# A change to a kernel

A Trainium2 kernel in raw Bass. Each change is traced through the code before it is run; then its result is given, and at the end why.

## The inputs

From the reference program:

~~~python
kernel_name = 'mk_gnn_resnorm_d2_gnn_r32_9b8321'
~~~

The reference program's inputs, by name, type and shape:

~~~text
x: float32 [3125, 128]
src: int32 [103125]
dst: int32 [103125]
edge_type_8: int32 [103125]
edge_weight: float32 [103125]
L0_gnn_conv_w: float32 [3, 128, 128]
L0_gnn_conv_b: float32 [3, 128]
L0_gnn_lin_w: float32 [128, 512]
L0_gnn_lin_b: float32 [128]
L1_gnn_bases: float32 [4, 128, 128]
L1_gnn_w_comp: float32 [8, 4]
~~~

## The kernel

This version passes the check below. Parts that the changes do not touch are left out, as marked.

~~~python
import concourse.bass as bass
from concourse import mybir
from contextlib import ExitStack
def build_program(nc, x, src, dst, etype, eweight, conv_w, conv_b, lin_w, lin_b, bases, w_comp, out):
    fp32, bf16 = mybir.dt.float32, mybir.dt.bfloat16
    i32, u32 = mybir.dt.int32, mybir.dt.uint32
    ALU = mybir.AluOpType
    ACT = mybir.ActivationFunctionType
    AX = mybir.AxisListType
    ds = bass.ds
    P = 128
    N, D = x.shape
    E = src.shape[0]
    LAYERS = conv_w.shape[0]
    RELS, NB = w_comp.shape
    BLK = 125
    NBLK = N // BLK
    ROWL = E // BLK
    TILES = -(-E // P)
    TPB = 33
    NCHK = -(-TILES // TPB)
    LTILES = TILES - TPB * (NCHK - 1)
    LNODES = N - P * (NCHK - 1)
    PADN = 4095
    assert N == NBLK * BLK and E == ROWL * BLK and 0 < LNODES <= P
    BW = 5
    QW = BW * NBLK
    WIN = 256
    WUSE = WIN - 1
    UB = 5
    NBUK = UB * P
    SSTEP = 165
    NSMP = E // SSTEP // BLK
    GRP = 4
    GN = GRP * BW
    NGRP = -(-(N // BW) // GRP)
    CH = 480
    GPC = CH // GN
    NCH = -(-N // CH)
    LASTG = NGRP - GPC * (NCH - 1)
    CW = [CH] * (NCH - 1) + [N - CH * (NCH - 1)]
    SW = [CH] * (NCH - 1) + [LASTG * GN]
    COFF = [CH * NBLK * c for c in range(NCH)]
    ADJ = COFF[-1] + NBLK * SW[-1]
    UBT = 4
    NUB = -(-NBLK // UBT)
    WN = 48
    WBACK = 21
    LO = [P * j // TPB - WBACK for j in range(TPB)]
    MAGIC = 12582912.0
    EPS = 1e-5
    BIG = 6 * P
    TAILR = TILES - BIG
    LEFT = E - (TILES - 1) * P
    ctx = ExitStack()
    with ctx:
        def sb(name, shape, dt):
            return ctx.enter_context(nc.sbuf_tensor(name, shape, dt))
        def sem(name):
            return ctx.enter_context(nc.semaphore(name))
        arena = sb("arena", [P, ADJ], bf16)
# ... lines 62 to 81 left out
        def carve(byte, cols, dt, size):
            return arena[:, byte // 2:(byte + cols * size) // 2].bitcast(dt)
# ... lines 84 to 89 left out
        EW = UB * WIN
# ... lines 91 to 96 left out
        RAW = 7 * P
# ... lines 98 to 108 left out
        SLOTS = 4
# ... lines 110 to 116 left out
        OHC = 2 * P * GRP * 2
# ... lines 118 to 122 left out
        RB = CH * NBLK * 2
        h_old = [carve(RB * l, N, fp32, 4) for l in range(LAYERS)]
        basesS = carve(12544, NB * D, fp32, 4).rearrange("p (b d) -> p b d", b=NB)
        srcI = carve(14592, TILES, u32, 4)
        dl = carve(17920, TILES, fp32, 4)
# ... lines 128 to 130 left out
        coef = carve(2 * RB + 12800, TILES * NB, fp32, 4).rearrange("p (t b) -> p t b", b=NB)
# ... lines 132 to 135 left out
        aggf = carve(4 * RB + 16896, NB * P, fp32, 4).rearrange("p (b n) -> p b n", b=NB)
        bnst = carve(4 * RB + 18944, UBT * 8, fp32, 4).rearrange("p (t s) -> p t s", t=UBT)
        mv = carve(4 * RB + 19072, NBLK * 2, fp32, 4).rearrange("p (t s) -> p t s", s=2)
        rstd = carve(4 * RB + 19328, NBLK, fp32, 4)
        iota_w = carve(4 * RB + 19456, WN, fp32, 4)
        shift = carve(4 * RB + 20224, NBLK, fp32, 4)
        iota_wf = carve(4 * RB + 19712, P, fp32, 4)
        ystage = carve(4 * RB + 20480, 2 * D, fp32, 4).rearrange("p (s d) -> p s d", s=2)
        fst = carve(4 * RB + 21504, 16, fp32, 4)
        idxg = carve(4 * RB + 21632, TPB, u32, 4)
        x1r = carve(2 * RB, NCHK * D, fp32, 4).rearrange("p (s d) -> p s d", s=NCHK)
        gat = carve(5 * RB, TPB * D, fp32, 4).rearrange("p (j d) -> p j d", j=TPB)
        MS = 3
        mov = carve(5 * RB + 17408, MS * NB * WN, fp32, 4).rearrange("p (s b w) -> p s b w", s=MS, b=NB)
        zeros = arena[:, (5 * RB + 20480) // 2:(5 * RB + 20480) // 2 + 512]
        H4 = 12544
        g_h = [carve(H4 * l, N, fp32, 4) for l in range(LAYERS)]
        g_hs = carve(H4 * 3, N, fp32, 4)
        g_iota = carve(H4 * 4, N, fp32, 4)
        g_hot = carve(H4 * 5, N, fp32, 4)
        G0 = H4 * 6
        g_dst, g_src, g_w, g_ty = [carve(G0 + 3328 * a, TILES, dt, 4) for a, dt in enumerate((fp32, u32, fp32, fp32))]
        g_relw = carve(G0 + 4 * 3328, TILES, fp32, 4)
        g_coef = carve(G0 + 5 * 3328, TILES * NB, fp32, 4).rearrange("p (t b) -> p t b", b=NB)
        g_xb = carve(G0 + 33280, NBLK * D, fp32, 4).rearrange("p (s d) -> p s d", s=NBLK)
        g_tab = carve(G0 + 46080, NBLK * D, fp32, 4).rearrange("p (s d) -> p s d", s=NBLK)
        g_rows = carve(G0 + 58880, D, fp32, 4)
# ... lines 163 to 170 left out
        table_d = nc.dram_tensor("table_scratch", [N, D], fp32, kind="Internal").ap()
        dinv_d = nc.dram_tensor("dinv_scratch", [NBUK * BW], fp32, kind="Internal").ap()
        edge_d = [nc.dram_tensor(f"edge_scratch{a}", [P, TILES], dt, kind="Internal").ap()
                  for a, dt in enumerate((fp32, u32, fp32, fp32, fp32))]
        h_d = [nc.dram_tensor(f"h_scratch{l}", [P, N], fp32, kind="Internal").ap() for l in range(LAYERS)]
        x1_d = nc.dram_tensor("x1_scratch", [N, D], fp32, kind="Internal").ap()
        ps = ctx.enter_context(nc.psum_tensor("ps", [P, 8, 512], fp32))
# ... lines 178 to 212 left out
        s_agg = sem("aggregated")
        s_rd = sem("aggregate_read")
        s_exp = sem("exp_ready")
        s_h = sem("h_ready")
        s_hs = sem("h_stored")
        s_back = [sem(f"reloaded{r}") for r in range(6)]
        s_xb = sem("x_plus_bias")
        s_lin = sem("lin_ready")
        s_var = sem("variance_ready")
        s_std = sem("std_ready")
        s_shift = sem("shift_ready")
        s_x1 = sem("x1_ready")
        s_x1d = sem("x1_stored")
        s_x1r = sem("x1_rows_loaded")
        s_iw = sem("places_in_psum")
        s_pad = sem("edge_tail_padded")
        s_idx = sem("indices_ready")
        s_g = [sem(f"gathered{g}") for g in range(3)]
        s_m = sem("moving_ready")
        s_mu = sem("tile_done")
        s_zero = sem("zeros_made")
        s_fold = sem("chunk_folded")
        s_af = sem("chunk_sum_ready")
        s_fin = sem("chunk_transformed")
        s_fv = sem("chunk_variance")
        s_fs = sem("chunk_std")
        s_y = sem("chunk_normalised")
        s_out = sem("chunk_stored")
        s_flag = sem("flag_ready")
        s_vch = sem("dve_chain")
        s_ach = sem("act_chain")
        s_pch = sem("pool_chain")
# ... lines 245 to 257 left out
        e_exp = sem("g_exp_ready")
        e_h = sem("g_h_ready")
        e_lin = sem("g_product_ready")
        e_lc = sem("g_product_taken")
        e_var = sem("g_variance_ready")
        e_std = sem("g_std_ready")
        e_x1 = sem("g_x1_ready")
        e_x1d = sem("g_x1_stored")
        e_agg = sem("g_aggregate_copied")
        e_y = sem("g_result_ready")
        e_out = sem("g_result_stored")
        e_nop = sem("g_wait_taken")
        GG = TPB // 3
        NJ = 2 + 8 + NCH + 6
        def cover(j):
            need = min(N, (j + 1) * UBT * BLK)
            return -(-need // CH)
        def blocks_of(j):
            return range(UBT * j, min(NBLK, UBT * (j + 1)))
        def agg_bank(l, c):
            return c % 3 if l == 0 else c % 5
        block = ctx.enter_context(nc.Block())
        GC = UBT * BLK
        GW = [min(N, GC * (c + 1)) - GC * c for c in range(NUB)]
        PASSES = 1 + LAYERS + NB
        def general_sp(sp):
            sp.wait_ge(s_x1d, 16 * NUB)
            sp.wait_ge(s_zero, 3)
            sp.dma_start(hT[:, :], h_d[0]).then_inc(e_ld, 16)
            for t, a in ((g_dst, 4), (g_src, 1), (g_w, 3), (g_ty, 2)):
                sp.dma_start(t[:, :], edge_d[a]).then_inc(e_ld, 16)
            sp.dma_start(g_bases[:, :, :], bases.rearrange("b i o -> i b o")).then_inc(e_ld, 16)
            sp.dma_start(g_linb[:, :], lin_b.rearrange("(o d) -> o d", o=1).broadcast_to([P, D])).then_inc(e_ld, 16)
            sp.dma_start(g_xb[0:BLK], x.rearrange("(s p) d -> p s d", p=BLK)).then_inc(e_ld, 16)
            for l in range(LAYERS):
# ... lines 293 to 298 left out
            sp.wait_ge(e_out, 16)
        def general_pool(pool):
            pool.wait_ge(s_x1d, 16 * NUB)
            nc.gpsimd.iota(g_iota[:, :], pattern=[[1, N]], base=0, channel_multiplier=0, allow_small_or_imprecise_dtypes=True).then_inc(e_io, 1)
            nc.gpsimd.memset(g_rows[:, :], 1.0).then_inc(e_io, 1)
            nc.gpsimd.memset(g_zero[:, :], 0.0).then_inc(e_io, 1)
            nc.gpsimd.memset(g_nop[:, :], 0.0).then_inc(e_nop, 1)
            for p in range(1, PASSES):
                table = table_d if p <= LAYERS else x1_d
                if p <= LAYERS:
                    pool.wait_ge(e_td, 16 * p)
                else:
                    pool.wait_ge(e_x1d, 16)
                with pool.Fori(0, TILES) as t:
                    pool.wait_ge(e_idx, t + (TILES * (p - 1) + 1))
                    pool.wait_ge(e_nop, t + (TILES * (p - 1) + 1))
                    nc.gpsimd.tensor_tensor(g_nop[:, 0:1], epst[:, 0:1], epst[:, 0:1], ALU.add).then_inc(e_nop, 1)
                    nc.gpsimd.indirect_dma_start(out=g_rows[:, :], out_offset=None, in_=table,
                                                 in_offset=bass.IndirectOffsetOnAxis(ap=g_idx1[:, 0:1], axis=0)).then_inc(e_ga[p - 1], 16)
        def general_act(act):
            act.wait_ge(e_mm, TILES + 1)
            for c in range(NUB):
                ins = nc.scalar.activation(dinv_all[:, GC * c:GC * c + GW[c]], ps[:, c, 0:GW[c]], ACT.Sqrt, bias=onesf[:, 0:1])
                ins.then_inc(e_sq, 1)
            for l in range(LAYERS):
                for c in range(NUB):
                    act.wait_ge(e_min, NUB * l + c + 1)
                    nc.scalar.activation(work[:, 1, 0:GW[c]], work[:, 1, 0:GW[c]], ACT.Exp).then_inc(e_exp, 1)
            for r in range(2):
                act.wait_ge(e_var, r + 1)
                nc.scalar.activation(g_std[0:BLK, 0:NBLK], g_mv[0:BLK, :, 1], ACT.Sqrt, bias=epst[0:BLK, 0:1]).then_inc(e_std, 1)
        def general_dve(dve, link):
            V = nc.vector
# ... lines 332 to 341 left out
            def onehots(p):
                with dve.Fori(0, TILES) as t:
                    dve.wait_ge(e_mm, t + ((TILES + 1) * p + 1))
                    if p > 0:
                        V.tensor_copy(g_idx1[:, 0:1], g_src[:, ds(t, 1)]).then_inc(e_idx, 1)
                    if p <= LAYERS:
                        V.tensor_scalar(g_hot[:, :], g_iota[:, :], g_dst[:, ds(t, 1)], None, ALU.is_equal).then_inc(e_hot, 1)
                    else:
                        co = g_coef[:, ds(t, 1), p - 1 - LAYERS]
                        V.tensor_scalar(g_hot[:, :], g_iota[:, :], g_dst[:, ds(t, 1)], co, ALU.is_equal, ALU.mult).then_inc(e_hot, 1)
                dve.wait_ge(e_mm, (TILES + 1) * (p + 1))
# ... lines 353 to 378 left out
            def take(n, j, into):
                b0, nb = blocks_of(j)[0], len(blocks_of(j))
                dve.wait_ge(e_lin, NUB * n + j + 1)
                o = into[0:BLK, b0:b0 + nb, :]
                V.tensor_tensor(o, ps[0:BLK, 7, 0:nb * D].rearrange("p (s d) -> p s d", d=D), o, ALU.add).then_inc(e_lc, 1)
            def norm(r, v):
                for s in range(NBLK):
                    link(V.bn_stats(g_bn[0:BLK, 0:6], v[0:BLK, s, :]))
                    ins = V.bn_aggr(g_mv[0:BLK, s, :], g_bn[0:BLK, 0:6])
                    ins.then_inc(e_var, 1) if s == NBLK - 1 else link(ins)
                dve.wait_ge(e_std, r + 1)
                link(V.reciprocal(g_std[0:BLK, 0:NBLK], g_std[0:BLK, 0:NBLK]))
                for s in range(NBLK):
                    ins = V.tensor_scalar(v[0:BLK, s, :], v[0:BLK, s, :], g_mv[0:BLK, s, 0:1], g_std[0:BLK, s:s + 1], ALU.subtract, ALU.mult)
                    ins.then_inc((e_x1, e_y)[r], 1) if s == NBLK - 1 else link(ins)
# ... lines 394 to 409 left out
        def general_pe(pe):
            T = nc.tensor
            pe.wait_ge(e_io, 3)
            pe.wait_ge(e_ld, 16 * 8)
            def tiles(p):
                with pe.Fori(0, TILES) as t:
                    if p > 0:
                        pe.wait_ge(e_ga[p - 1], t * 16 + 16)
                    pe.wait_ge(e_hot, t + (TILES * p + 1))
                    for c in range(NUB):
                        last = T.matmul(ps[:, c, 0:GW[c]], g_rows[:, :], g_hot[:, GC * c:GC * c + GW[c]],
                                        start=False, stop=False, skip_group_check=True)
                    last.then_inc(e_mm, 1)
            def clear():
                for c in range(NUB):
                    last = T.matmul(ps[:, c, 0:GW[c]], g_zero[:, :], g_iota[:, 0:GW[c]],
                                    start=True, stop=False, skip_group_check=True)
                last.then_inc(e_mm, 1)
# ... lines 428 to 466 left out
        def _(sp):
# ... lines 468 to 495 left out
            sp.dma_start(srcI[:, :], edge_d[1]).then_inc(s_back[0], 16)
            sp.dma_start(dl[:, :], edge_d[0]).then_inc(s_back[0], 16)
            sp.dma_start(basesS[:, :, :], bases.rearrange("b i o -> i b o")).then_inc(s_back[0], 16)
            sp.dma_start(wE[:, :], edge_d[3]).then_inc(s_back[1], 16)
            sp.dma_start(tyE[:, :], edge_d[2]).then_inc(s_back[1], 16)
            sp.dma_start(linbB[:, :], lin_b.rearrange("(o d) -> o d", o=1).broadcast_to([P, D])).then_inc(s_back[1], 16)
            for l in range(1, LAYERS):
                sp.wait_ge(s_h, NCH * l)
# ... lines 504 to 510 left out
            FULL = P * (NCHK - 1)
# ... lines 512 to 514 left out
            with sp.If(covered == 1):
                sp.wait_ge(s_x1d, 16 * NUB)
                sp.dma_start(x1r[:, 0:NCHK - 1, :], x1_d[0:FULL, :].rearrange("(s p) d -> p s d", p=P)).then_inc(s_x1r, 16)
                sp.dma_start(x1r[0:LNODES, NCHK - 1, :], x1_d[FULL:N, :]).then_inc(s_x1r, 16)
                with sp.Fori(0, NCHK - 1) as c:
                    sp.wait_ge(s_y, c + 1)
                    sp.dma_start(out_v[ds(c, 1), :, :].rearrange("s p d -> (s p) d"), ystage[:, 0, :]).then_inc(s_out, 16)
                sp.wait_ge(s_y, NCHK)
                sp.dma_start(out[FULL:N, :], ystage[0:LNODES, 0, :]).then_inc(s_out, 16)
                sp.wait_ge(s_out, 16 * NCHK)
            with sp.Else():
                general_sp(sp)
        @block.gpsimd
        def _(pool):
            for a in range(4):
                nc.gpsimd.memset(raws[a][:, 6, :], PADN if a == 0 else 0).then_inc(s_pad, 1)
            nc.gpsimd.iota(thr[:, :], pattern=[[BW, NBUK]], base=0, channel_multiplier=0, allow_small_or_imprecise_dtypes=True).then_inc(s_iota, 1)
            nc.gpsimd.iota(thr_g[:, :], pattern=[[BW * P, UB]], base=0, channel_multiplier=BW, allow_small_or_imprecise_dtypes=True).then_inc(s_iota, 1)
            nc.gpsimd.iota(iota_f[:, :], pattern=[[1, P]], base=0, channel_multiplier=-1, allow_small_or_imprecise_dtypes=True).then_inc(s_iota, 1)
            nc.gpsimd.iota(iota_v[:, :, :], pattern=[[1, P], [0, 2]], base=0, channel_multiplier=0, allow_small_or_imprecise_dtypes=True).then_inc(s_iota, 1)
            nc.gpsimd.iota(baseT[:, :], pattern=[[P, TILES]], base=0, channel_multiplier=0, allow_small_or_imprecise_dtypes=True).then_inc(s_iota, 1)
            nc.gpsimd.memset(ones[:, :], 1.0).then_inc(s_const, 1)
            nc.gpsimd.memset(onesf[:, :], 1.0).then_inc(s_const, 1)
# ... lines 538 to 541 left out
            edges_of = [a.rearrange("(n o) -> n o", o=1) for a in (dst, src)]
            pool.wait_ge(s_idxs, 1)
            for b in range(UB):
                nc.gpsimd.indirect_dma_start(out=swin[:, b, :], out_offset=None, in_=edges_of[0],
                                             in_offset=bass.IndirectOffsetOnAxis(ap=idx_s[:, b:b + 1], axis=0)).then_inc(s_swin, 16)
            pool.wait_ge(s_idxw, 1)
            for b in range(UB):
                for a, win in enumerate((dwin, ewin)):
                    nc.gpsimd.indirect_dma_start(out=win[:, b, 0:WUSE], out_offset=None, in_=edges_of[a],
                                                 in_offset=bass.IndirectOffsetOnAxis(ap=idx_w[:, b:b + 1], axis=0)).then_inc(s_bwin, 16)
            for t in range(NUB + 1):
                if t < NUB:
                    b0, nb = blocks_of(t)[0], len(blocks_of(t))
                    pool.wait_ge(s_hi, t + 1)
                    wk = work[0:BLK, t % 3, 0:nb * D].rearrange("p (s d) -> p s d", d=D)
                    nc.gpsimd.tensor_tensor(wk, wk, u[0:BLK, b0:b0 + nb, 0, :], ALU.subtract).then_inc(s_r1, 1)
                if t >= 1:
                    b0, nb = blocks_of(t - 1)[0], len(blocks_of(t - 1))
                    pool.wait_ge(s_mid, t)
                    wk = work[0:BLK, (t - 1) % 3, 0:nb * D].rearrange("p (s d) -> p s d", d=D)
                    nc.gpsimd.tensor_tensor(u[0:BLK, b0:b0 + nb, 2, :], wk, u[0:BLK, b0:b0 + nb, 1, :], ALU.subtract).then_inc(s_u, 1)
            pool.wait_ge(s_agg, NCH * (LAYERS - 1) + 5)
            nc.gpsimd.iota(iota_w[:, :], pattern=[[1, WN]], base=0, channel_multiplier=0, allow_small_or_imprecise_dtypes=True).then_inc(s_zero, 1)
            nc.gpsimd.memset(carry[:, :], 0.0).then_inc(s_zero, 1)
            pool.wait_ge(s_agg, NCH * (LAYERS - 1) + 6)
            nc.gpsimd.memset(zeros[:, :], 0.0).then_inc(s_zero, 1)
            pool.wait_ge(s_flag, 1)
            covered = pool.value_load(flag[0:1, 0:1], min_val=0, max_val=1)
            with pool.If(covered == 1):
                def gathers(c, first, count=TPB):
                    for g in range(-(-count // GG)):
                        pool.wait_ge(s_idx, 3 * c + g + 1)
                        if not first:
                            pool.wait_ge(s_mu, TPB * c - TPB + GG * (g + 1))
                        pool.wait_ge(s_x1d, 16 * NUB)
                        if not first or g:
                            pool.wait_ge(s_pch, c * 3 + g)
                        nc.gpsimd.tensor_tensor(fst[:, 12:13], epst[:, 0:1], epst[:, 0:1], ALU.add).then_inc(s_pch, 1)
                        for j in range(GG * g, min(count, GG * (g + 1))):
                            nc.gpsimd.indirect_dma_start(out=gat[:, j, :], out_offset=None, in_=x1_d,
                                                         in_offset=bass.IndirectOffsetOnAxis(ap=idxg[:, j:j + 1], axis=0)).then_inc(s_g[g], 16)
                gathers(0, True)
                with pool.Fori(1, NCHK - 1) as c:
                    gathers(c, False)
                gathers(NCHK - 1, False, count=LTILES)
            with pool.Else():
                general_pool(pool)
        @block.scalar
        def _(act):
            for a in range(3):
                act.wait_ge(s_raw[a], 48)
                nc.scalar.copy(rawf[a][:, 0:6, :], raws[a][:, 0:6, :]).then_inc(s_rawf, 1)
                nc.scalar.copy(rawf[a][0:TAILR, 6, :], raws[a][0:TAILR, 6, :]).then_inc(s_rawf, 1)
            n = 0
            def take(dest, rows, cols):
                nonlocal n
                act.wait_ge(s_job, n + 1)
                nc.scalar.copy(dest, ps[0:rows, n % 7, 0:cols]).then_inc(s_ev, 1)
                n += 1
            take(wT[:, :, :].rearrange("p l d -> p (l d)"), P, LAYERS * D)
# ... lines 602 to 626 left out
            def write_block(c, i, slot):
                region = adj[:, COFF[c]:COFF[c] + NBLK * SW[c]].rearrange("p (s n) -> p s n", s=NBLK)
                k = GPC * c + 2 * i + slot
                act.wait_ge(s_blk, k + 1)
                at = i * (2 * GN) + slot * GN
                nc.scalar.copy(region[:, :, at:at + GN], ps[:, 3 + k % SLOTS, 0:GN * NBLK].rearrange("p (n s) -> p s n", s=NBLK), saturate=False).then_inc(s_ach, 1)
                counts = ps[:, 3 + k % SLOTS, 0:GN * NBLK]
                nc.scalar.activation(above[k % SLOTS], counts, ACT.Relu, bias=minus7[:, 0:1], accum_out=over[:, k:k + 1]).then_inc(s_adj, 1)
            def parts(l, t):
                if t < NUB:
                    b0, nb = blocks_of(t)[0], len(blocks_of(t))
                    act.wait_ge(s_uf, NUB * l + t + 1)
                    nc.scalar.copy(u[0:BLK, b0:b0 + nb, 0, :], work[0:BLK, t % 3, 0:nb * D].rearrange("p (s d) -> p s d", d=D)).then_inc(s_hi, 1)
                if 0 < t <= NUB:
                    b0, nb = blocks_of(t - 1)[0], len(blocks_of(t - 1))
                    act.wait_ge(s_r1, NUB * l + t)
                    nc.scalar.copy(u[0:BLK, b0:b0 + nb, 1, :], work[0:BLK, (t - 1) % 3, 0:nb * D].rearrange("p (s d) -> p s d", d=D)).then_inc(s_mid, 1)
            def exps(l, c):
                act.wait_ge(s_rd, 2 * NCH * l + 2 * c + 2)
                nc.scalar.activation(work[:, 1, 0:CW[c]], work[:, 1, 0:CW[c]], ACT.Exp).then_inc(s_exp, 1)
# ... lines 647 to 667 left out
            for j in range(NUB + 1):
                if j < NUB:
                    b0, nb = blocks_of(j)[0], len(blocks_of(j))
                    act.wait_ge(s_var, j + 1)
                    nc.scalar.activation(rstd[0:BLK, b0:b0 + nb], mv[0:BLK, b0:b0 + nb, 1], ACT.Sqrt, bias=epst[0:BLK, 0:1]).then_inc(s_std, 1)
                if j > 0:
                    b0, nb = blocks_of(j - 1)[0], len(blocks_of(j - 1))
                    act.wait_ge(s_shift, j)
                    for q in range(b0, b0 + nb):
                        ins = nc.scalar.activation(xb[0:BLK, q, :], xb[0:BLK, q, :], ACT.Identity, bias=shift[0:BLK, q:q + 1], scale=rstd[0:BLK, q:q + 1])
                        ins.then_inc(s_x1, 1) if q == b0 + nb - 1 else ins.then_inc(s_ach, 1)
            act.wait_ge(s_flag, 1)
            covered = act.value_load(flag[0:1, 0:1], min_val=0, max_val=1)
            with act.If(covered == 1):
                act.wait_ge(s_zero, 3)
                nc.scalar.copy(ps[:, 4, 0:WN], iota_w[:, :]).then_inc(s_iw, 1)
                with act.Fori(0, NCHK) as c:
                    act.wait_ge(s_fv, c + 1)
                    nc.scalar.activation(fst[:, 8:9], fst[:, 7:8], ACT.Sqrt, bias=epst[:, 0:1]).then_inc(s_fs, 1)
            with act.Else():
                general_act(act)
        @block.vector
        def _(dve):
            chain = [0]
            def link(ins):
                chain[0] = chain[0] + 1
                ins.then_inc(s_vch, 1)
                dve.wait_ge(s_vch, chain[0])
            def rolled(lo, hi, links, body):
                start = chain[0]
                with dve.Fori(lo, hi) as i:
                    chain[0] = (i - lo) * links + start
                    body(i)
                chain[0] = start + links * (hi - lo)
            V = nc.vector
# ... lines 703 to 707 left out
            for k in range(NSMP):
                V.tensor_scalar(cmp[0:BLK, k, :], thr[0:BLK, :], samp[0:BLK, k:k + 1], None, ALU.is_gt).then_inc(s_cmp, 1)
            dve.wait_ge(s_cnt, 1)
            link(V.tensor_scalar(pos[:, 0, :], ps[:, 7, 0:UB], float(SSTEP), float(-SSTEP), ALU.mult, ALU.add))
# ... lines 712 to 735 left out
            link(V.tensor_scalar(hif[:, :, :], hif[:, :, :], MAGIC, None, ALU.subtract))
            V.scalar_tensor_tensor(swf[:, :, :], hif[:, :, :], float(-BLK), swf[:, :, :], ALU.mult, ALU.add).then_inc(s_win, 1)
            for b in range(UB):
                link(V.tensor_scalar(dwf[:, b, :], dwf[:, b, :], thr_g[:, b:b + 1], None, ALU.subtract))
            link(V.memset(dwf[:, :, WUSE:WIN], -1.0))
            V.scalar_tensor_tensor(hif[:, :, :], dwf[:, :, :], float(NBLK), hif[:, :, :], ALU.mult, ALU.add).then_inc(s_win, 1)
            for b in range(UB):
                for k in range(BW):
# ... lines 744 to 753 left out
            BANK0 = [0, 1, 2, 7, 0, 1, 2]
            def onehots(k, pair, first, groups=2):
                if not first:
                    dve.wait_ge(s_blk, k - (SLOTS - 2))
                for a in range(2):
                    w = (P, QW)[a]
                    codes = sT[a][:, ds(k * 8, 8 * groups)].rearrange("p (j t) -> p j t", t=2)
                    V.tensor_tensor(hot[pair][a][:, 0:GRP * groups, 0:w, :], iota_v[:, None, 0:w, :].broadcast_to([P, GRP * groups, w, 2]),
                                    codes[:, :, None, :].broadcast_to([P, GRP * groups, w, 2]), ALU.is_equal).then_inc(s_hot, 1)
            def scaled(l, t):
                b0, nb = blocks_of(t)[0], len(blocks_of(t))
                dve.wait_ge(s_w, NUB * l + t + 1)
                if t >= 3:
                    dve.wait_ge(s_u, NUB * l + t - 2)
                bank = BANK0[t] if l == 0 else 5 + t % 3
                wk = work[0:BLK, t % 3, 0:nb * D].rearrange("p (s d) -> p s d", d=D)
                V.tensor_tensor(wk, ps[0:BLK, bank, 0:nb * D].rearrange("p (s d) -> p s d", d=D),
                                dinv_col[0:BLK, b0:b0 + nb, None].broadcast_to([BLK, nb, D]), ALU.mult).then_inc(s_uf, 1)
# ... lines 772 to 803 left out
            def relation(r):
                link(V.scalar_tensor_tensor(relw[:, :], tyE[:, :], float(r), wE[:, :], ALU.is_equal, ALU.mult))
                for b in range(NB):
                    s = compB[:, r * NB + b:r * NB + b + 1]
                    if r == 0:
                        link(V.tensor_scalar(coef[:, :, b], relw[:, :], s, None, ALU.mult))
                    else:
                        link(V.scalar_tensor_tensor(coef[:, :, b], relw[:, :], s, coef[:, :, b], ALU.mult, ALU.add))
# ... lines 812 to 837 left out
            for c in range(NCH):
                post(1, c)
                if c == 0:
                    V.tensor_scalar(totals[:, 2:3], excess[:, :], 0.0, float(E) / P, ALU.is_equal, ALU.mult).then_inc(s_tot, 1)
                elif c <= RELS // 2:
                    relation(c - 1)
            L = LAYERS - 1
# ... lines 845 to 859 left out
            for t in range(NUB + 1):
                if t < NUB:
# ... lines 862 to 867 left out
                    for q in range(nb):
                        ins = V.bn_aggr(mv[0:BLK, b0 + q, :], bnst[0:BLK, q, 0:6])
                        ins.then_inc(s_var, 1) if q == nb - 1 else link(ins)
                    dve.wait_ge(s_var, t + 1)
                if t > 0:
                    b0, nb = blocks_of(t - 1)[0], len(blocks_of(t - 1))
                    dve.wait_ge(s_std, t)
                    link(V.reciprocal(rstd[0:BLK, b0:b0 + nb], rstd[0:BLK, b0:b0 + nb]))
                    V.scalar_tensor_tensor(shift[0:BLK, b0:b0 + nb], mv[0:BLK, b0:b0 + nb, 0], -1.0, rstd[0:BLK, b0:b0 + nb],
                                           ALU.mult, ALU.mult).then_inc(s_shift, 1)
            dve.wait_ge(s_x1, NUB)
            dve.wait_ge(s_back[0], 48)
            before = chain[0]
            dve.wait_ge(s_flag, 1)
            covered = dve.value_load(flag[0:1, 0:1], min_val=0, max_val=1)
            with dve.If(covered == 1):
                def indices(c, g, count=TPB):
                    w = min(count, GG * (g + 1)) - GG * g
                    V.tensor_copy(idxg[:, GG * g:GG * g + w], srcI[:, ds(c * TPB + GG * g, w)]).then_inc(s_idx, 1)
                for g in range(3):
                    indices(0, g)
                dve.wait_ge(s_iw, 1)
                dve.wait_ge(s_x1r, 32)
                def moving(c, j, first):
                    if not first:
                        dve.wait_ge(s_mu, c * TPB + (j - MS + 1))
                    V.scalar_tensor_tensor(mov[:, j % MS, :, :], ps[:, 4:5, 0:WN].broadcast_to([P, NB, WN]),
                                           dl[:, ds(c * TPB + j, 1)],
                                           coef[:, ds(c * TPB + j, 1), :].rearrange("p t b -> p (t b)")[:, :, None].broadcast_to([P, NB, WN]),
                                           ALU.is_equal, ALU.mult).then_inc(s_m, 1)
                def fold(c, count=TPB):
                    dve.wait_ge(s_mu, c * TPB + count)
                    link(V.tensor_tensor(acc[:, :], ps[:, 0, 0:NB * P], carry[:, :], ALU.add))
                    V.tensor_copy(carry[:, :], ps[:, 1, 0:NB * P]).then_inc(s_fold, 1)
                    dve.wait_ge(s_fold, c + 1)
                def stats(c):
                    dve.wait_ge(s_fin, c + 1)
                    yv = ystage[:, 1, :]
                    link(V.tensor_tensor(yv, ps[:, 3, 0:D], x1r[:, ds(c, 1), :].rearrange("p s d -> p (s d)"), ALU.add))
                    link(V.bn_stats(fst[:, 0:6], yv))
                    V.memset(fst[:, 10:11], 0.0)
                    V.bn_aggr(fst[:, 6:8], fst[:, 0:6]).then_inc(s_fv, 1)
                def norm(c, first):
                    dve.wait_ge(s_fs, c + 1)
                    link(V.reciprocal(fst[:, 9:10], fst[:, 8:9]))
                    if not first:
                        dve.wait_ge(s_out, c * 16)
                    V.tensor_scalar(ystage[:, 0, :], ystage[:, 1, :], fst[:, 6:7], fst[:, 9:10], ALU.subtract, ALU.mult).then_inc(s_y, 1)
                    dve.wait_ge(s_y, c + 1)
                def chunk(c, head, second=False, count=TPB, following=TPB):
                    at_stats, at_norm = (17, 21) if count == TPB else (11, 13)
                    for j in range(count):
                        moving(c, j, head and j < MS)
                        if j == 1 and not head:
                            fold(c - 1)
                        if j == 8 and not head:
                            dve.wait_ge(s_mu, c * TPB + 6)
                            V.tensor_tensor(aggf[:, :, :].rearrange("p b n -> p (b n)"), ps[:, 2, 0:NB * P], acc[:, :], ALU.add).then_inc(s_af, 1)
                        if j == at_stats and not head:
                            stats(c - 1)
                        if j == at_norm and not head:
                            norm(c - 1, second)
                        for g in range(-(-following // GG)):
                            if j == min(GG * g + 5, TPB - 1):
                                dve.wait_ge(s_g[g], 16 * GG * (c + 1))
                                indices(c + 1, g, following)
                chunk(0, True)
                chunk(1, False, second=True)
                rolled(2, NCHK - 2, 4, lambda c: chunk(c, False))
                chunk(NCHK - 2, False, following=LTILES)
                chunk(NCHK - 1, False, count=LTILES, following=0)
                fold(NCHK - 1, LTILES)
                V.tensor_copy(aggf[:, :, :].rearrange("p b n -> p (b n)"), acc[:, :]).then_inc(s_af, 1)
                stats(NCHK - 1)
                norm(NCHK - 1, False)
            with dve.Else():
                chain[0] = before
                general_dve(dve, link)
        @block.tensor
        def _(pe):
            T = nc.tensor
            pe.wait_ge(s_const, 6)
            pe.wait_ge(s_cmp, NSMP)
            for b in range(UB):
                for k in range(NSMP):
                    last = T.matmul(ps[:, 7, b:b + 1], cmp[0:BLK, k, P * b:P * (b + 1)], ones[0:BLK, 0:1], start=(k == 0), stop=(k == NSMP - 1))
            last.then_inc(s_cnt, 1)
            n = 0
            def job(parts):
                nonlocal n
                if n >= 7:
                    pe.wait_ge(s_ev, n - 6)
                for o0, o1, src_ap, rows in parts:
                    last = T.transpose(ps[0:src_ap.shape[1], n % 7, o0:o1], src_ap, ident[0:rows, 0:rows])
                last.then_inc(s_job, 1)
                n += 1
            pe.wait_ge(s_wl, 64)
# ... lines 965 to 985 left out
            def products(l, j):
                bank = BANK0[j] if l == 0 else 5 + j % 3
                for q, s in enumerate(blocks_of(j)):
                    last = T.matmul(ps[0:BLK, bank, D * q:D * (q + 1)], hT[:, BLK * s:BLK * (s + 1)],
                                    wT[:, l, :], start=True, stop=True)
                last.then_inc(s_w, 1)
            def build(k, slot, first, c=None, q0=0, count=0):
                pe.wait_ge(s_hot, k // 2 * 2 + 2)
                if not first:
                    pe.wait_ge(s_adj, k - (SLOTS - 1))
                done = 0
                for at in range(2 * GRP):
# ... lines 998 to 1000 left out
                    if at == 2 * GRP - 1:
                        last.then_inc(s_blk, 1)
                    while done < count * (at + 1) // (2 * GRP):
                        one_row(0, c, q0 + done // 3, done % 3, first=(q0 == 0))
                        done += 1
            def one_row(l, c, s, k, first=False, end=False):
                region = adj[0:BLK, COFF[c]:COFF[c] + NBLK * SW[c]].rearrange("p (s n) -> p s n", s=NBLK)
                return T.matmul(ps[:, agg_bank(l, c), 0:CW[c]], u[0:BLK, s, k, :], region[:, s, 0:CW[c]],
                                start=(first and s == 0 and k == 0), stop=(end and k == 2))
            def rows(l, c, s, first=False, end=False):
                for k in range(3):
                    last = one_row(l, c, s, k, first, end)
                return last
            def own_loops(l, c):
                lo, end = CH * c, CH * c + CW[c]
                while lo < end:
                    s = lo // BLK
                    hi = min(end, BLK * (s + 1))
                    for k in range(3):
                        T.matmul(ps[:, agg_bank(l, c), lo - CH * c:hi - CH * c], u[0:BLK, s, k, :], identb[0:BLK, lo - BLK * s:hi - BLK * s],
                                 start=False, stop=False)
                    lo = hi
# ... lines 1023 to 1030 left out
            for c in range(1, NCH):
# ... lines 1032 to 1047 left out
                own_loops(0, c - 1)
                rows(0, c - 1, NBLK - 1, end=True).then_inc(s_agg, 1)
            pe.wait_ge(s_adj, NGRP)
            pe.wait_ge(s_rd, 2 * (NCH - 1 - 3) + 1)
            for s in range(NBLK - 1):
                rows(0, NCH - 1, s, first=(s == 0))
            own_loops(0, NCH - 1)
            rows(0, NCH - 1, NBLK - 1, end=True).then_inc(s_agg, 1)
            for l in range(1, LAYERS):
                for j in range(NUB):
# ... lines 1058 to 1061 left out
                for c in range(NCH):
                    if c >= 5:
                        pe.wait_ge(s_rd, 2 * NCH * l + 2 * (c - 5) + 1)
                    if l == LAYERS - 1 and c == 1:
                        pe.wait_ge(s_tot, 3)
                        pe.wait_ge(s_dl, 1)
                        T.matmul(ps[0:1, 7, 0:3], onesf[:, 0:1], totals[:, 0:3], start=True, stop=True).then_inc(s_totp, 1)
                    for s in range(NBLK - 1):
                        if c == 0 and s % UBT == 0:
# ... lines 1071 to 1074 left out
                    own_loops(l, c)
                    rows(l, c, NBLK - 1, end=True).then_inc(s_agg, 1)
            pe.wait_ge(s_flag, 1)
            pe.wait_ge(s_hs, 16 * LAYERS + 16)
            pe.wait_ge(s_back[0], 48)
            for j in range(NUB):
                pe.wait_ge(s_h, NCH * (LAYERS - 1) + cover(j))
                if j >= 3:
                    pe.wait_ge(s_var, j - 2)
                for q, s in enumerate(blocks_of(j)):
                    for k in range(LAYERS + 1):
                        hk = h_old[k] if k < LAYERS else hT
                        last = T.matmul(ps[0:BLK, 5 + j % 3, D * q:D * (q + 1)], hk[:, BLK * s:BLK * (s + 1)], linT[:, k, :],
                                        start=(k == 0), stop=(k == LAYERS))
                last.then_inc(s_lin, 1)
            pe.wait_ge(s_flag, 1)
            covered = pe.value_load(flag[0:1, 0:1], min_val=0, max_val=1)
            with pe.If(covered == 1):
                pe.wait_ge(s_zero, 3)
                pe.wait_ge(s_x1, NUB)
                NPREV = sum(1 for j in range(TPB) if LO[j] < 0)
                def tile(c, j, count):
                    if j % GG == 0:
                        pe.wait_ge(s_g[j // GG], c * (16 * GG) + 16 * min(GG, count - j))
                    pe.wait_ge(s_m, c * TPB + (j + 1))
                    cuts = [(2, LO[j], min(0, LO[j] + WN)), (0, max(0, LO[j]), min(P, LO[j] + WN)), (1, max(P, LO[j]), LO[j] + WN)]
                    off = {0: 0, 1: -P, 2: P}
                    for bank, a, b in cuts:
                        if a >= b:
                            continue
                        o = ps[:, bank, 0:NB * P].rearrange("p (b n) -> p b n", b=NB)[:, :, a + off[bank]:b + off[bank]]
                        last = T.matmul(o, gat[:, j, :], mov[:, j % MS, :, a - LO[j]:b - LO[j]], start=False, stop=False, skip_group_check=True)
                    last.then_inc(s_mu, 1)
                def finish(c):
                    pe.wait_ge(s_af, c + 1)
                    for b in range(NB):
                        last = T.matmul(ps[:, 3, 0:D], aggf[:, b, :], basesS[:, b, :], start=(b == 0), stop=(b == NB - 1))
                    last.then_inc(s_fin, 1)
                def chunk(c, head, count=TPB):
                    if not head:
                        pe.wait_ge(s_fold, c)
                    for bank in (2, 0, 1):
                        T.matmul(ps[:, bank, 0:NB * P], zeros[:, 0:P], zeros[:, 0:NB * P], start=True, stop=False, skip_group_check=True)
                    for j in range(count):
                        tile(c, j, count)
                        if j == min(12, count - 5) and not head:
                            finish(c - 1)
                chunk(0, True)
                with pe.Fori(1, NCHK - 1) as c:
                    chunk(c, False)
                chunk(NCHK - 1, False, LTILES)
                finish(NCHK - 1)
            with pe.Else():
                general_pe(pe)
_INS = ['x', 'src', 'dst', 'edge_type_8', 'edge_weight', 'L0_gnn_conv_w', 'L0_gnn_conv_b', 'L0_gnn_lin_w',
        'L0_gnn_lin_b', 'L1_gnn_bases', 'L1_gnn_w_comp']
_OUTS = [((3125, 128), 'float32')]
def kernel(**inputs):
# ... lines 1133 to 1138 left out
    for name in _INS:
        a = _np.ascontiguousarray(inputs[name])
        arrays[f"in_{name}_dram"] = a
        args.append(nc.dram_tensor(f"in_{name}_dram", a.shape, _mybir.dt.from_np(a.dtype), kind="ExternalInput").ap())
    for i, (shape, dtype) in enumerate(_OUTS):
        dt = _mybir.dt.from_np(_np.dtype(dtype))
        args.append(nc.dram_tensor(f"out_{i}_dram", shape, dt, kind="ExternalOutput").ap())
# ... lines 1146 to 1150 left out
~~~

## The check

Each version is built for the chip and then run in the instruction-level simulator with its race detector on. The run must end, and the outputs must be finite and agree with the reference within bounds. A version can fail by a data race, a semaphore race, a deadlock, NaN or inf, wrong values, a read of memory that it has not written, or a refusal by the build. The simulator fills memory that was never written with NaN and refuses most reads of bytes that still belong to an earlier tile. The race detector takes semaphore waits and drains, with what follows from them, as order. Queue order serves between TensorE's matmuls and transposes, except in the row-tile case below; on another engine it does not order a compute instruction's write after an earlier compute instruction's read, whatever the distance. It also counts as data races, when nothing orders them, two engines on one PSUM bank and 32-partition quadrant, reads included; two matmuls from different row tiles of one tiling mode into one bank and quadrant; and two Pool instructions in which different Q7 cores both read or both write the same 16 partitions, the cores being counted from each operand's start partition. A wait on an engine's compute instruction covers its earlier compute instructions. Most reads of SBUF or PSUM bytes last written under another tensor's name are refused, padding included.

## Change 1, to the kernel above

~~~diff
--- before.py
+++ after.py
@@ -18,6 +18,9 @@
     ROWL = E // BLK
     TILES = -(-E // P)
     TPB = 33
+    BT = 3
+    TB = TPB // BT
+    GB = [0, 12, 24, TPB]
     NCHK = -(-TILES // TPB)
     LTILES = TILES - TPB * (NCHK - 1)
     LNODES = N - P * (NCHK - 1)
@@ -145,8 +148,9 @@
         idxg = carve(4 * RB + 21632, TPB, u32, 4)
         x1r = carve(2 * RB, NCHK * D, fp32, 4).rearrange("p (s d) -> p s d", s=NCHK)
         gat = carve(5 * RB, TPB * D, fp32, 4).rearrange("p (j d) -> p j d", j=TPB)
-        MS = 3
-        mov = carve(5 * RB + 17408, MS * NB * WN, fp32, 4).rearrange("p (s b w) -> p s b w", s=MS, b=NB)
+        MS = 4
+        mov = carve(5 * RB + 21504, MS * BT * NB * WN, fp32, 4).rearrange("p (s i b w) -> p s i b w", s=MS, i=BT, b=NB)
+        places = arena[:, (5 * RB + 16896) // 2:(5 * RB + 16896) // 2 + TPB * WN].rearrange("p (j w) -> p j w", w=WN)
         zeros = arena[:, (5 * RB + 20480) // 2:(5 * RB + 20480) // 2 + 512]
         H4 = 12544
         g_h = [carve(H4 * l, N, fp32, 4) for l in range(LAYERS)]
@@ -224,12 +228,12 @@
         s_x1 = sem("x1_ready")
         s_x1d = sem("x1_stored")
         s_x1r = sem("x1_rows_loaded")
-        s_iw = sem("places_in_psum")
         s_pad = sem("edge_tail_padded")
         s_idx = sem("indices_ready")
-        s_g = [sem(f"gathered{g}") for g in range(3)]
+        s_g = [sem(f"gathered{q}") for q in range(TB)]
+        s_oh = sem("places_ready")
         s_m = sem("moving_ready")
-        s_mu = sem("tile_done")
+        s_mu = sem("tiles_done")
         s_zero = sem("zeros_made")
         s_fold = sem("chunk_folded")
         s_af = sem("chunk_sum_ready")
@@ -267,7 +271,6 @@
         e_y = sem("g_result_ready")
         e_out = sem("g_result_stored")
         e_nop = sem("g_wait_taken")
-        GG = TPB // 3
         NJ = 2 + 8 + NCH + 6
         def cover(j):
             need = min(N, (j + 1) * UBT * BLK)
@@ -569,17 +572,15 @@
             covered = pool.value_load(flag[0:1, 0:1], min_val=0, max_val=1)
             with pool.If(covered == 1):
                 def gathers(c, first, count=TPB):
-                    for g in range(-(-count // GG)):
+                    for g in range(sum(1 for a in GB if a < count)):
                         pool.wait_ge(s_idx, 3 * c + g + 1)
-                        if not first:
-                            pool.wait_ge(s_mu, TPB * c - TPB + GG * (g + 1))
                         pool.wait_ge(s_x1d, 16 * NUB)
                         if not first or g:
                             pool.wait_ge(s_pch, c * 3 + g)
                         nc.gpsimd.tensor_tensor(fst[:, 12:13], epst[:, 0:1], epst[:, 0:1], ALU.add).then_inc(s_pch, 1)
-                        for j in range(GG * g, min(count, GG * (g + 1))):
+                        for j in range(GB[g], min(count, GB[g + 1])):
                             nc.gpsimd.indirect_dma_start(out=gat[:, j, :], out_offset=None, in_=x1_d,
-                                                         in_offset=bass.IndirectOffsetOnAxis(ap=idxg[:, j:j + 1], axis=0)).then_inc(s_g[g], 16)
+                                                         in_offset=bass.IndirectOffsetOnAxis(ap=idxg[:, j:j + 1], axis=0)).then_inc(s_g[j // BT], 16)
                 gathers(0, True)
                 with pool.Fori(1, NCHK - 1) as c:
                     gathers(c, False)
@@ -680,7 +681,6 @@
             covered = act.value_load(flag[0:1, 0:1], min_val=0, max_val=1)
             with act.If(covered == 1):
                 act.wait_ge(s_zero, 3)
-                nc.scalar.copy(ps[:, 4, 0:WN], iota_w[:, :]).then_inc(s_iw, 1)
                 with act.Fori(0, NCHK) as c:
                     act.wait_ge(s_fv, c + 1)
                     nc.scalar.activation(fst[:, 8:9], fst[:, 7:8], ACT.Sqrt, bias=epst[:, 0:1]).then_inc(s_fs, 1)
@@ -882,21 +882,30 @@
             covered = dve.value_load(flag[0:1, 0:1], min_val=0, max_val=1)
             with dve.If(covered == 1):
                 def indices(c, g, count=TPB):
-                    w = min(count, GG * (g + 1)) - GG * g
-                    V.tensor_copy(idxg[:, GG * g:GG * g + w], srcI[:, ds(c * TPB + GG * g, w)]).then_inc(s_idx, 1)
+                    a, w = GB[g], min(count, GB[g + 1]) - GB[g]
+                    if w > 0:
+                        V.tensor_copy(idxg[:, a:a + w], srcI[:, ds(c * TPB + a, w)]).then_inc(s_idx, 1)
+                def spots(c, g, count=TPB):
+                    a, w = GB[g], min(count, GB[g + 1]) - GB[g]
+                    if w > 0:
+                        V.tensor_tensor(places[:, a:a + w, :], iota_w[:, None, :].broadcast_to([P, w, WN]),
+                                        dl[:, ds(c * TPB + a, w)][:, :, None].broadcast_to([P, w, WN]), ALU.is_equal).then_inc(s_oh, 1)
                 for g in range(3):
                     indices(0, g)
-                dve.wait_ge(s_iw, 1)
+                dve.wait_ge(s_zero, 3)
+                spots(0, 0)
                 dve.wait_ge(s_x1r, 32)
-                def moving(c, j, first):
-                    if not first:
-                        dve.wait_ge(s_mu, c * TPB + (j - MS + 1))
-                    V.scalar_tensor_tensor(mov[:, j % MS, :, :], ps[:, 4:5, 0:WN].broadcast_to([P, NB, WN]),
-                                           dl[:, ds(c * TPB + j, 1)],
-                                           coef[:, ds(c * TPB + j, 1), :].rearrange("p t b -> p (t b)")[:, :, None].broadcast_to([P, NB, WN]),
-                                           ALU.is_equal, ALU.mult).then_inc(s_m, 1)
-                def fold(c, count=TPB):
-                    dve.wait_ge(s_mu, c * TPB + count)
+                def moving(c, q, head, n=BT):
+                    if BT * q in GB:
+                        dve.wait_ge(s_oh, 3 * c + (GB.index(BT * q) + 1))
+                    if q >= MS:
+                        dve.wait_ge(s_mu, c * TB + (q - MS + 1))
+                    elif not head and q < TB % MS:
+                        dve.wait_ge(s_mu, c * TB - (TB % MS - 1 - q))
+                    V.tensor_tensor(mov[:, q % MS, 0:n, :, :], places[:, BT * q:BT * q + n, None, :].broadcast_to([P, n, NB, WN]),
+                                    coef[:, ds(c * TPB + BT * q, n), :][:, :, :, None].broadcast_to([P, n, NB, WN]), ALU.mult).then_inc(s_m, 1)
+                def fold(c, batches=TB):
+                    dve.wait_ge(s_mu, c * TB + batches)
                     link(V.tensor_tensor(acc[:, :], ps[:, 0, 0:NB * P], carry[:, :], ALU.add))
                     V.tensor_copy(carry[:, :], ps[:, 1, 0:NB * P]).then_inc(s_fold, 1)
                     dve.wait_ge(s_fold, c + 1)
@@ -915,28 +924,33 @@
                     V.tensor_scalar(ystage[:, 0, :], ystage[:, 1, :], fst[:, 6:7], fst[:, 9:10], ALU.subtract, ALU.mult).then_inc(s_y, 1)
                     dve.wait_ge(s_y, c + 1)
                 def chunk(c, head, second=False, count=TPB, following=TPB):
-                    at_stats, at_norm = (17, 21) if count == TPB else (11, 13)
-                    for j in range(count):
-                        moving(c, j, head and j < MS)
-                        if j == 1 and not head:
+                    at_stats, at_norm = (6, 7) if count == TPB else (4, 4)
+                    for q in range(-(-count // BT)):
+                        moving(c, q, head, min(BT, count - BT * q))
+                        if q == 1 and not head:
                             fold(c - 1)
-                        if j == 8 and not head:
-                            dve.wait_ge(s_mu, c * TPB + 6)
+                            indices(c, 2, count)
+                        if q == 0 and not head:
+                            indices(c, 1, count)
+                        if q in (2, 6):
+                            spots(c, (q + 2) // 4, count)
+                        if q == 9:
+                            spots(c + 1, 0, following)
+                        if q == 3 and not head:
+                            dve.wait_ge(s_mu, c * TB + 2)
                             V.tensor_tensor(aggf[:, :, :].rearrange("p b n -> p (b n)"), ps[:, 2, 0:NB * P], acc[:, :], ALU.add).then_inc(s_af, 1)
-                        if j == at_stats and not head:
+                        if q == at_stats and not head:
                             stats(c - 1)
-                        if j == at_norm and not head:
+                        if q == at_norm and not head:
                             norm(c - 1, second)
-                        for g in range(-(-following // GG)):
-                            if j == min(GG * g + 5, TPB - 1):
-                                dve.wait_ge(s_g[g], 16 * GG * (c + 1))
-                                indices(c + 1, g, following)
+                        if q == 7:
+                            indices(c + 1, 0, following)
                 chunk(0, True)
                 chunk(1, False, second=True)
                 rolled(2, NCHK - 2, 4, lambda c: chunk(c, False))
                 chunk(NCHK - 2, False, following=LTILES)
                 chunk(NCHK - 1, False, count=LTILES, following=0)
-                fold(NCHK - 1, LTILES)
+                fold(NCHK - 1, -(-LTILES // BT))
                 V.tensor_copy(aggf[:, :, :].rearrange("p b n -> p (b n)"), acc[:, :]).then_inc(s_af, 1)
                 stats(NCHK - 1)
                 norm(NCHK - 1, False)
@@ -1092,19 +1106,20 @@
             with pe.If(covered == 1):
                 pe.wait_ge(s_zero, 3)
                 pe.wait_ge(s_x1, NUB)
-                NPREV = sum(1 for j in range(TPB) if LO[j] < 0)
                 def tile(c, j, count):
-                    if j % GG == 0:
-                        pe.wait_ge(s_g[j // GG], c * (16 * GG) + 16 * min(GG, count - j))
-                    pe.wait_ge(s_m, c * TPB + (j + 1))
+                    q = j // BT
+                    if j % BT == 0:
+                        pe.wait_ge(s_g[q], c * (16 * BT) + 16 * min(BT, count - j))
+                        pe.wait_ge(s_m, c * TB + (q + 1))
                     cuts = [(2, LO[j], min(0, LO[j] + WN)), (0, max(0, LO[j]), min(P, LO[j] + WN)), (1, max(P, LO[j]), LO[j] + WN)]
                     off = {0: 0, 1: -P, 2: P}
                     for bank, a, b in cuts:
                         if a >= b:
                             continue
                         o = ps[:, bank, 0:NB * P].rearrange("p (b n) -> p b n", b=NB)[:, :, a + off[bank]:b + off[bank]]
-                        last = T.matmul(o, gat[:, j, :], mov[:, j % MS, :, a - LO[j]:b - LO[j]], start=False, stop=False, skip_group_check=True)
-                    last.then_inc(s_mu, 1)
+                        last = T.matmul(o, gat[:, j, :], mov[:, q % MS, j % BT, :, a - LO[j]:b - LO[j]], start=False, stop=False, skip_group_check=True)
+                    if j % BT == BT - 1 or j == count - 1:
+                        last.then_inc(s_mu, 1)
                 def finish(c):
                     pe.wait_ge(s_af, c + 1)
                     for b in range(NB):
@@ -1117,7 +1132,7 @@
                         T.matmul(ps[:, bank, 0:NB * P], zeros[:, 0:P], zeros[:, 0:NB * P], start=True, stop=False, skip_group_check=True)
                     for j in range(count):
                         tile(c, j, count)
-                        if j == min(12, count - 5) and not head:
+                        if j == min(14, count - 3) and not head:
                             finish(c - 1)
                 chunk(0, True)
                 with pe.Fori(1, NCHK - 1) as c:
~~~

### Trace

1. Hunks in order.
   - Constants `BT = 3`, `TB = 11`, `GB = [0, 12, 24, 33]` arrive.
   - `mov` moves to byte `5 * RB + 21504` with `MS = 4` slots of 3 tiles. A bf16 `places` appears at `5 * RB + 16896`.
   - `s_iw` goes, `s_g` becomes 11 semaphores, `s_oh` is new, and `s_mu` and `s_m` count batches. `GG` goes.
   - Pool gathers use groups of 12, 12 and 9 and lose the `s_mu` wait.
   - ACT loses the copy into PSUM bank 4.
   - DVE gets `spots`, a batched `moving`, and new places for `indices`, `fold`, `stats` and `norm`.
   - PE `tile` waits and increments per batch, and `finish` moves. `NPREV` goes.

2. Sizes. `N = 3125`, `NBLK = 25`. `NSMP` uses `E // 165 // 125`, and `TPB = 33` with `0 < LNODES <= 128` forces `NCHK = 25`, so `TILES` lies in 793..825. With E = 33·3125 = 103125, `TILES = 806` and `LTILES = 14`. The counts below use this E. `aggf` occupies 2048 bytes, so `NB = 4`.

3. Space. `RB = 480·25·2 = 24000`. `NCH = 7`, `LASTG = 157 − 144 = 13`, `ADJ = 72000 + 25·260 = 78500` elements, 157000 bytes. `gat` ends at 5·RB + 16896. `places` takes 33·48·2 = 3168, ending at 20064, below `zeros` at 20480, which ends at 21504. `mov` takes 4·3·4·48·4 = 9216, ending at 5·RB + 30720 = 150720, inside the arena. No printed fast-path tensor overlaps.

4. Does `mov` hit live data? Slots 1 to 3 extend past byte 144000, where the adjacency chunk 6 lies. Its last readers are the PE aggregation matmuls of layer `LAYERS - 1`. DVE passes `dve.wait_ge(s_x1, NUB)`, which follows `s_lin`, raised by later PE matmuls, so those reads are over. Some carves are left out (lines 128 to 135). Should `xb` sit there, `dve.wait_ge(s_x1r, 32)` still precedes `moving`, and SP loads `x1r` only after `s_x1d` reaches 16·NUB. `places` is written before that wait, but only 512 of its bytes lie outside the old `mov`; the printed layout leaves those between `gat` and the old `mov`.

5. `places` contents. `iota_w` comes from Pool; `dve.wait_ge(s_zero, 3)` covers it. `dl` is covered by `s_back[0] >= 48`. The 0/1 comparison is exact in bf16, and multiplying by fp32 `coef` into fp32 `mov` gives what the old fused operation gave. Both new `tensor_tensor` patterns have at most three free dims, as `onehots` has.

6. `s_oh` counts. `spots(0, 0)` gives 1. In chunk c, q = 2 gives group (2+2)//4 = 1, q = 6 gives group 2, q = 9 gives group 0 of c+1. `moving` waits at q = 0, 4, 8 for 3c+1, 3c+2, 3c+3. Chunk 24: `spots(24, 0, 14)` at chunk 23 writes 12 tiles and `spots(24, 1, 14)` writes 2; q = 4 waits for 74, which is 72 + 2. All are met by earlier DVE instructions.

7. Rewriting `places` on the same engine: is the write ordered after earlier reads, since DVE queue order does not do it? `spots(c, 1)` at q = 2 overwrites tiles 12..23, read by `moving(c-1, 4..7)`. `moving(c, 2)` has waited for `s_mu` 11c, and PE raised it after waiting on `s_m` for those operations. `spots(c, 2)` is covered by the same. `spots(c+1, 0)` at q = 9 follows a wait for 11c + 6, so `moving(c, 0..3)` has finished.

8. `mov` slots. In chunk c at q = 4, slot 0 waits for 11c + 1, batch 0. At the turn, chunk c−1 left q = 8, 9, 10 in slots 0, 1, 2. The `elif` waits 11c − 2, 11c − 1, 11c for q = 0, 1, 2, exactly those batches. For q = 3 there is no wait; slot 3 was last used by batch 7, and `fold(c-1)` at q = 1 waited for 11c. In the head chunk q = 0..3 are first uses.

9. Pool lost `pool.wait_ge(s_mu, ...)`. Can a gather overwrite `gat`, or `indices` overwrite `idxg`, too early?
   - `indices(c+1, 0)` at q = 7 follows `s_mu >= 11c + 4`: tiles 0..11, exactly `GB[1]`. PE had waited on `s_g[0..3]`, so those gathers had finished with `idxg` too.
   - `indices(c, 1)` at q = 0 follows 11c − 2, which is 9 batches of c−1; 8 are needed.
   - `indices(c, 2)` follows `fold(c-1)` with all 11.

   Pool waits on `s_idx`, so the order carries over to the gathers.

10. `s_idx` counts: three in the head, then chunk c raises 3c+1 (in c−1, q = 7), 3c+2, 3c+3 in the order Pool waits. Chunk 24 has w = 12, 2, and −10, the last skipped; Pool's `sum(1 for a in GB if a < 14)` is 2. `s_pch` stays three per full chunk.

11. `s_g[q]`: three DMAs of 16 per chunk, and PE waits for 48c + 48, the full sum. The Trainium skill's DMA page warns that in-flight DMAs sharing a semaphore can fill one another's count; here the full total is awaited and the next chunk's gathers on that semaphore start only after PE consumed this batch. Last batch, j = 12: 48·24 + 32, two DMAs. Nothing races.

12. Deadlock over the new order. PE batch 4 of chunk c needs `indices(c, 1)` (q = 0) and `moving(c, 4)`. Batch 8 needs `indices(c, 2)` (q = 1) and `moving(c, 8)`. After j = 14 PE waits for `s_af` c, raised by DVE at q = 3 after only 11c + 2. DVE at q = 6 waits for `s_fin` c, which PE gives after batch 4, whose `moving` DVE already issued. `norm` at q = 7 needs only ACT. PE at chunk start waits on `s_fold` c; `fold` depends on chunk c−1 only. In chunk 24, `finish` comes at j = 11, DVE raises `s_af` at q = 3, and stats and norm at q = 4 follow. `s_mu` ends with 5 increments (j = 2, 5, 8, 11, 13), and `fold` waits for 264 + 5. No cycle.

13. PSUM. Bank 2 is written while `LO[j] < 0`: `LO[5] = 19 − 21 = −2`, `LO[6] = 2`, so tiles 0..5, batches 0 and 1. DVE reads it after 11c + 2. PE clears it only after `s_fold`, whose instruction follows that read. Banks 0 and 1 are read in `fold` after the whole chunk, with PE held on `s_fold`. Bank 3 is read after `s_fin`; the next `finish` waits for a later `s_af`. Bank 4 is unused now.

14. `acc` and `aggf`. `fold` rewrites `acc` at q = 1 of the next chunk; the earlier read raised `s_af`, PE answered with `s_fin`, and DVE waited in `stats`. The next `aggf` write is covered by the same wait. `rolled(2, NCHK - 2, 4, ...)` needs four links: `fold` 1, `stats` 2, `norm` 1. Correct.

15. Leftover names: `GG`, `s_iw` and `NPREV` have no printed users left. Parts of `general_*` are left out, but the printed parts have none.

16. Forecast: no fault is found. The riskiest new access is the gather into `gat` without its own `s_mu` wait; it is closed by `indices` standing after `moving`'s `dve.wait_ge(s_mu, c * TB + (q - MS + 1))` and after the waits at q = 0 and `fold`. The version should pass; the unprinted carves leave a small remainder.

Verdict before the run: it passes the check (chance of passing: 88 in 100).

### Result

The version passed the check. It also gave the right result on a Trainium2 chip.

## Why change 1 passed

A near version failed with a data race:

~~~text
RaceCondition: Single-core race (core 0)
WRITE(arena) without proper synchronization with prior op READ(arena) which is PE instruction #3213, but this WRITE is only synchronized with PE instructions through #3210.
Prior Instruction I-7642 :  PE Matmult out=[dt.float32@ps_set+512:[[4096, 128], [1, 245]]] in=[dt.float8e5@arena_set+150500:[[157000, 125], [1, 245]], dt.bfloat16@u_set+256:[[9600, 125], [1, 128]]] start_tensor_calc=False stop_tensor_calc=False tile_size=(128, 128) tile_position=(0, 0) 
Current Instruction I-265 :  PL Memset wait:S[aggregated]>=20 out=[dt.bfloat16@arena_set+75360:[[78500, 128], [1, 512]]] mode=Const constant=0  update:S[zeros_made]++1
~~~

From that version to this one:

~~~diff
--- before.py
+++ after.py
@@ -151,6 +151,6 @@
         MS = 4
         mov = carve(5 * RB + 21504, MS * BT * NB * WN, fp32, 4).rearrange("p (s i b w) -> p s i b w", s=MS, i=BT, b=NB)
-        places = arena[:, (5 * RB + 17408) // 2:(5 * RB + 17408) // 2 + TPB * WN // 2 * 2].rearrange("p (j w) -> p j w", w=WN)
-        zeros = arena[:, (5 * RB + 30720) // 2:(5 * RB + 30720) // 2 + 512]
+        places = arena[:, (5 * RB + 16896) // 2:(5 * RB + 16896) // 2 + TPB * WN].rearrange("p (j w) -> p j w", w=WN)
+        zeros = arena[:, (5 * RB + 20480) // 2:(5 * RB + 20480) // 2 + 512]
         H4 = 12544
         g_h = [carve(H4 * l, N, fp32, 4) for l in range(LAYERS)]
~~~

The tightest place is arena packing. Pool clears `zeros` after only `pool.wait_ge(s_agg, NCH * (LAYERS - 1) + 6)`, printed in the message as `S[aggregated]>=20`: six of the seven chunks of the last layer are aggregated, chunk 6 is not.

The message reads the adjacency as fp8 from byte 150500, 245 columns wide, which is `CW` of chunk 6. With `COFF` 72000 for that chunk, the view likely starts at byte 78500, so chunk 5 spans 138500 to 150500.

The passing code adds `places` at `5 * RB + 16896`, bytes 136896 to 140064. `zeros` therefore keeps `5 * RB + 20480`, bytes 140480 to 141504, wholly in chunk 5, which the wait for 20 covers.

The near version put `places` at 17408, ending at 20576, past 20480, and moved `zeros` to `5 * RB + 30720`: byte 150720, the message's element 75360. That lies in chunk 6. Its memset was ordered with PE only through #3210, while #3213 still read bytes 150500 to 150745.

The new `mov`, 141504 to 150720, also enters chunk 6, by 220 bytes. DVE writes it after `dve.wait_ge(s_x1, NUB)`, which follows later PE matmuls. The deciding rule, that a wait covers only work up to its count, is seen in the message.

The trace in hindsight. The forecast was right. Step 3 decided the layout: `places` ends at 20064, "below `zeros` at 20480". No step tested `zeros` against the `s_agg` wait that the near version broke.

Step 4 is false in two places. "Slots 1 to 3 extend past byte 144000, where the adjacency chunk 6 lies": the message puts chunk 6 at 150500, so only the last 220 bytes of slot 3 reach it. "only 512 of its bytes lie outside the old `mov`": 512 before and 352 after make 864; 512 holds only for what `spots(0, 0)` writes. Its ordering through `s_x1` still holds.

Step 12 is false where it says "`norm` at q = 7 needs only ACT": except on its first call, `norm` also waits with `dve.wait_ge(s_out, c * 16)` for SP's stores of the earlier chunks. SP issues those after `s_y` counts that DVE has already raised, so no cycle follows.

Steps 6, 10, 11 and 12 use the E of step 2 for the last chunk. The result settles the doubt over unprinted carves for the checker.

To carry over. When scratch tensors are repacked over a buffer that is still being consumed chunk by chunk, work out in bytes which chunk each one covers, and check that the wait before its first write counts that chunk as finished.
